# A change to a kernel

A Trainium2 kernel in raw Bass for eight cores. Each change is traced through the code before it is run; then its result is given, and at the end why.

## The inputs

From the reference program:

~~~python
kernel_name = 'mk_dlrm_tower_d1_rec_r8_d5b4e5'
~~~

The reference program's inputs, by name, type and shape, before any split over the cores:

~~~text
dense_ctx: float32 [2048, 16]
ids: int32 [2048, 32]
tbl_0: float32 [1000, 32]
tbl_1: float32 [1000, 32]
tbl_2: float32 [1000, 32]
tbl_3: float32 [125000, 32]
tbl_4: float32 [1000, 32]
tbl_5: float32 [125000, 32]
tbl_6: float32 [1000, 32]
tbl_7: float32 [12500, 32]
tbl_8: float32 [1000, 32]
tbl_9: float32 [125000, 32]
tbl_10: float32 [12500, 32]
tbl_11: float32 [12500, 32]
tbl_12: float32 [125000, 32]
tbl_13: float32 [1000, 32]
tbl_14: float32 [12500, 32]
tbl_15: float32 [125000, 32]
tbl_16: float32 [125000, 32]
tbl_17: float32 [12500, 32]
tbl_18: float32 [1250, 32]
tbl_19: float32 [125000, 32]
tbl_20: float32 [1250, 32]
tbl_21: float32 [12500, 32]
tbl_22: float32 [12500, 32]
tbl_23: float32 [1000, 32]
tbl_24: float32 [1250, 32]
tbl_25: float32 [1250, 32]
tbl_26: float32 [1000, 32]
tbl_27: float32 [1250, 32]
tbl_28: float32 [1000, 32]
tbl_29: float32 [1000, 32]
tbl_30: float32 [1250, 32]
tbl_31: float32 [1000, 32]
W_top1: float32 [145, 512]
b_top1: float32 [512]
W_top2: float32 [512, 256]
b_top2: float32 [256]
W_top3: float32 [256, 1]
L0_rec_W0: float32 [128, 1024]
L0_rec_b0: float32 [128]
L0_rec_W1: float32 [128, 2048]
L0_rec_b1: float32 [128]
L0_rec_W2: float32 [1, 2048]
L0_rec_b2: float32 [1]
~~~

## The kernel

This version passes the check below. Parts that the changes do not touch are left out, as marked.

~~~python
import numpy as np
import concourse.bass as bass
from concourse import mybir
from contextlib import ExitStack
F32 = mybir.dt.float32
F32R = mybir.dt.float32r
I32 = mybir.dt.int32
ALU = mybir.AluOpType
ACT = mybir.ActivationFunctionType
AX = mybir.AxisListType
CORES = 8
B, F, D = 2048 // CORES, 32, 32
O = 128
H = O // 2
DENSE, HID1, HID2 = 16, 512, 256
T = 512
SB = T // D
NQ = B // SB
QUAD = 4
NK = NQ // QUAD
REP = 128 // F
ROT_PAIRS = F // REP // 2
GATHERS = SB * F // 128
SHIFT_S, SHIFT_HALF = 4, F // 2
SHIFT0 = [t % 4 + SHIFT_HALF * (t // 4) for t in range(2 * ROT_PAIRS)]
ROT = 2 * ROT_PAIRS
W0_TILES, W1_TILES, W2_TILES = 4, 16, QUAD
W1_SPLIT = W1_TILES // 2 + 2
AHEAD = 2
PICKS = 2 + ROT // 2
LAYER1 = [("L1", u, half, 0) for u in range(ROT_PAIRS) for half in range(2)]
STREAM = LAYER1[0:4] + [("L0", 0, 0, 2)] + LAYER1[4:6] + [("L0", 1, 0, 2)] + LAYER1[6:8]
FIRST_STREAM = (LAYER1[0:4] + [("L0", 0, 0, 1), ("L0", 1, 0, 1)] + LAYER1[4:6] + [("L0", 0, 0, 2)] + LAYER1[6:8]
                + [("L0", 1, 0, 2)])
def forms_of(entry):
    kind, u, half, _ = entry
    return "split" if kind == "L1" and half == 1 and u >= 1 else "whole"
P_RING, PART_RING = 8, 4
X_RING, XG_RING, XQ_RING, XREP_RING, DIRECT_RING = 3, 4, 3, 2, 3
LOW_BACK = 2
AT_Z0, AT_Z1 = 3, 6
AT_H1LO, AT_DIRECT = 7, 7
AT_V = 7
AT_X_MAIN = {**{(q, 9): q + AHEAD for q in range(1, NQ - AHEAD)}, (0, 6): 1, (0, 11): 2}
AT_FIRST_Z0 = 7
Z2_PRODUCT, Z2_SUM, Z2_OUT = (1, 3), (1, 5), (1, 6)
WARM_UP = 10
TOP_LOAD_STEP = 2
XS_AT = {0: [3], 1: [6], 3: [8], 4: [9], 5: [10, 11], 6: [12], 7: [13], 8: [14], 9: [15]}
XS_LATE = {0: [4, 5], 1: [7]}
XQ_AT = {1: [0, 1, 2, 3, 4, 5], 2: [6, 7], 4: [8], 5: [9], 6: [10, 11], 7: [12], 8: [13], 9: [14], 10: [15]}
def gather_after(q, g):
    if q < QUAD:
        return None if q < 3 else 1 + g // 2
    n = (q - QUAD) * GATHERS + g
    return 2 + 7 * n // 8 if q < 2 * QUAD else 20 + 2 * (n - QUAD * GATHERS)
TO_HID1, TO_HID2, TO_Y = [(13, 9), (14, 1), (14, 2), (14, 3)], (15, 3), (15, 5)
HID1_OUT, HID2_OUT, Y_OUT = {(14, 3): (0, 1), (14, 7): (2, 3)}, (15, 6), (15, 7)
MLP_BLOCKS = [(0, 3 * QUAD * SB), (3 * QUAD * SB, B)]
LAST_B = MLP_BLOCKS[-1][1] - MLP_BLOCKS[-1][0]
class Slot:
    def __init__(self, entry, step, at):
        self.kind, self.u, self.half, ahead = entry
        self.split = forms_of(entry) == "split"
        self.step, self.at = step, at
        self.q = step + ahead
def all_slots():
    slots = [Slot(e, -1, u) for u, e in enumerate([("L0", 0, 0, 1), ("L0", 1, 0, 1)])]
    for q in range(NQ):
        stream = FIRST_STREAM if q == 0 else STREAM if q + AHEAD < NQ else LAYER1
        slots += [Slot(e, q, at) for at, e in enumerate(stream)]
    part = 0
    for n, x in enumerate(slots):
        x.n = n + 1
        part += x.split
        x.part = part
    return slots
SLOTS = all_slots()
STEPS = {q: [x for x in SLOTS if x.step == q] for q in range(-1, NQ)}
PARTS = [x for x in SLOTS if x.split]
FIRST_L1 = next(x.n for x in SLOTS if x.kind == "L1")
def slot_of(kind, q, u, half=0):
    return next(x for x in SLOTS if (x.kind, x.q, x.u, x.half) == (kind, q, u, half))
def last_of(kind, q):
    return [x for x in SLOTS if (x.kind, x.q) == (kind, q)][-1]
def windows(xs, q, first, rows):
    return bass.AP(tensor=xs.tensor, offset=xs.offset + (2 * F * q + first) * T,
                   ap=[[T, F], [SHIFT_S * T, REP], [1, rows * T]])
def scratch_rows(xs, q, n):
    return bass.AP(tensor=xs.tensor, offset=xs.offset + 2 * F * q * T + GATHERS * D * n,
                   ap=[[T, F], [F * T, 2], [1, GATHERS * D]])
def px_unit(q):
    return q if q < QUAD else QUAD - 1 + q // QUAD
def last_chunk(unit):
    return unit if unit < QUAD else QUAD * (unit - QUAD + 2) - 1
PX_AT = {(0, 5): 1, (0, 10): 2, (1, 6): 3, **{(QUAD * k - AHEAD, 8): QUAD - 1 + k for k in range(1, NK)}}
def build(nc, table, ids, dense_ctx, w0_d, w0x_d, w1_d, w2_d, bias_d, ones_d, pick_d,
          W_top1, b_top1, W_top2, b_top2, W_top3, out):
    ctx = ExitStack()
    with ctx:
        def sb(name, shape, dt=F32):
            return ctx.enter_context(nc.sbuf_tensor(name, shape, dt))
        def ps(name, shape):
            return ctx.enter_context(nc.psum_tensor(name, shape, F32))
        def sem(name):
            return ctx.enter_context(nc.semaphore(name))
        xs = nc.dram_tensor("x_scratch", (NQ, 2 * F, T), F32).ap()
        ids_t = sb("ids_t", [128, NQ * GATHERS + 1], I32)
        idx, base = ids_t[:, 0:NQ * GATHERS], ids_t[:, NQ * GATHERS:NQ * GATHERS + 1]
        XG = sb("XG", [128, XG_RING, GATHERS * D])
        XQ, XQrot = sb("XQ", [128, XQ_RING, T]), sb("XQrot", [128, T])
        xrep = sb("xrep", [128, XREP_RING, T])
        xrot = sb("xrot", [128, X_RING, ROT, T])
# ... lines 114 to 116 left out
        P = sb("P", [128, P_RING, 2, T])
        Phi, Plo = sb("Phi", [128, PART_RING, 2, T], F32R), sb("Plo", [128, PART_RING, 2, T], F32R)
        PX = sb("PX", [128, T])
# ... lines 120 to 123 left out
        Qp = sb("Qp", [128, T])
# ... lines 125 to 128 left out
        w0x_sum, w0x_low = sb("w0x_sum", [128, 4, 128]), sb("w0x_low", [128, 2, 128])
        W0xhi, W0xmix = sb("W0xhi", [128, 4, 128], F32R), sb("W0xmix", [128, 2, 128], F32R)
        W0f, W1f = sb("W0f", [128, W0_TILES, 128]), sb("W1f", [128, W1_TILES, 128])
        split_tiles = W1_TILES - W1_SPLIT
        W1hi, W1lo = sb("W1hi", [128, split_tiles, 128], F32R), sb("W1lo", [128, split_tiles, 128], F32R)
        W2hi, W2lo = sb("W2hi", [128, W2_TILES, 128], F32R), sb("W2lo", [128, W2_TILES, 128], F32R)
# ... lines 135 to 143 left out
        bt2_row, wt3_row = (w0x[0:n, r, 0:2, :].rearrange("p q n -> p (q n)") for r, n in ((0, 1), (1, LAST_B)))
        y, hid2_last = xrep[0:1, 0, 0:MLP_BLOCKS[0][1]], xrep[0:LAST_B, 1, 0:HID2]
        w0a, w0b = (hid1[:, 2 * n:2 * n + 2, :].rearrange("p k n -> p (k n)").rearrange("p (t n) -> p t n", n=128)
                    for n in range(2))
        w2 = hid2[:, :, :].rearrange("p k n -> p (k n)").rearrange("p (t n) -> p t n", n=128)
        pick = P[:, P_RING - 1, :, :].rearrange("p t n -> p (t n)").rearrange("p (k n) -> p k n", n=128)
        first_banks, last_banks = ps("first_banks", [128, 4, T]), ps("last_banks", [128, 4, T])
        pz1, pV = first_banks[:, 0:2, :], first_banks[:, 2:4, :]
        pz0, pM = last_banks[:, 0:2, :], last_banks[:, 2:4, :]
        def picked(k):
            banks, k = (first_banks, k) if k < QUAD else (last_banks, k - QUAD)
            return banks[:, :, GATHERS * D * k:GATHERS * D * k + GATHERS * D]
        def by_blocks(a):
            return a.rearrange("p (n c) -> p n c", n=REP)
        idx_loaded, idx_ready = sem("idx_loaded"), sem("idx_ready")
        w0_loaded, w0x_loaded, w2_loaded, bias_loaded = (sem("w0_loaded"), sem("w0x_loaded"), sem("w2_loaded"),
                                                         sem("bias_loaded"))
        top_loaded, w1f_loaded = sem("top_loaded"), sem("w1f_loaded")
        w2f_loaded, pick_loaded = sem("w2f_loaded"), sem("pick_loaded")
        pick_done, copied_a, copied_v, h_spread = (sem("pick_done"), sem("copied_a"), sem("copied_v"),
                                                   sem("h_spread"))
        w0_sum, w_hi, w_low_rows, w_lo, z2m_zero = (sem("w0_sum"), sem("w_hi"), sem("w_low_rows"), sem("w_lo"),
                                                    sem("z2m_zero"))
        xg_gathered = [sem(f"xg_gathered{r}") for r in range(XG_RING)]
        xs_written = [sem(f"xs_written{r}") for r in range(XG_RING)]
        xq_loaded = [sem(f"xq_loaded{r}") for r in range(XQ_RING)]
        xqrot_loaded = sem("xqrot_loaded")
        xrep_loaded = [sem(f"xrep_loaded{r}") for r in range(XREP_RING)]
        early_loaded = [sem(f"early_loaded{r}") for r in range(X_RING)]
        across_loaded = {q: sem(f"across_loaded{q}") for q in (1, 2)}
        late_loaded = [sem(f"late_loaded{r}") for r in range(X_RING)]
        h_made = sem("h_made")
        h_loaded = [sem(f"h_loaded{r}") for r in range(2)]
        made = sem("made")
        hi_ready, lo_ready, main_done = sem("hi_ready"), sem("lo_ready"), sem("main_done")
        px_made, pxhi_ready, pxlo_ready = sem("px_made"), sem("pxhi_ready"), sem("pxlo_ready")
# ... lines 180 to 187 left out
        TOP_LOADS = 10
        def gathered(q):
            return xg_gathered[q % XG_RING], 16 * GATHERS * (q // XG_RING + 1)
        def written(q):
            return xs_written[q % XG_RING], 16 * REP * (q // XG_RING + 1)
        def write_scratch(engine, q, parts):
            engine.wait_ge(*gathered(q))
            for n in parts:
                engine.dma_start(scratch_rows(xs, q, n), XG[F * n:F * n + F, q % XG_RING, :].unsqueeze(1)
                                 .broadcast_to([F, 2, GATHERS * D])).then_inc(xs_written[q % XG_RING], 16)
        def turn(q, ring):
            return 16 * (q // ring + 1)
        def turn_past_first(q, ring):
            return 16 * ((q + ring - 1) // ring)
        def hid1_psum(blk, m):
            first, end = MLP_BLOCKS[blk]
            n = end - first
            if blk == 0:
                return pM[:, m // 2, n * (m % 2):n * (m % 2) + n]
            return pM[:, m, 0:n] if m < 2 else pz0[:, m % 2, 0:n]
        block = ctx.enter_context(nc.Block())
        @block.sync
        def _(sp):
            def load_xrep(q):
                if q >= XREP_RING:
                    sp.wait_ge(made, last_of("L0", q - XREP_RING).n)
                    if q - XREP_RING < QUAD:
                        sp.wait_ge(px_made, q - XREP_RING + 1)
                sp.wait_ge(*written(q))
                sp.dma_start(xrep[:, q % XREP_RING, :], xs[q, 0:F, :].unsqueeze(1).broadcast_to([F, REP, T])
                             ).then_inc(xrep_loaded[q % XREP_RING], 16)
            def load_early(q):
                if q >= X_RING:
                    sp.wait_ge(made, slot_of("L1", q - X_RING, 1, 1).n)
                sp.wait_ge(*written(q))
                sp.dma_start(xrot[:, q % X_RING, 0:ROT // 2, :].rearrange("p r t -> p (r t)"),
                             windows(xs, q, SHIFT0[0], ROT // 2)).then_inc(early_loaded[q % X_RING], 16)
            def load_across(q):
                sp.wait_ge(*written(q))
                sp.dma_start(xrot[:, q % X_RING, ROT // 2, :], windows(xs, q, SHIFT0[ROT // 2], 1)).then_inc(across_loaded[q], 16)
            def load_late(q):
                if q >= X_RING:
                    sp.wait_ge(made, last_of("L1", q - X_RING).n)
                    if q - X_RING < QUAD:
                        sp.wait_ge(px_made, q - X_RING + 1)
                sp.wait_ge(*written(q))
                first = ROT // 2 + (q < X_RING)
                sp.dma_start(xrot[:, q % X_RING, first:ROT, :].rearrange("p r t -> p (r t)"),
                             windows(xs, q, SHIFT0[first], ROT - first)).then_inc(late_loaded[q % X_RING], 16)
            def load_xq(q):
                k, c = divmod(q, QUAD)
                rows = slice(F * c, F * c + F)
                if k >= XQ_RING:
                    sp.wait_ge(q_done, k - XQ_RING + 1)
                sp.wait_ge(*written(q))
                sp.dma_start(XQ[rows, k % XQ_RING, :], xs[q, 0:F, :]).then_inc(xq_loaded[k % XQ_RING], 16)
                if k >= 1:
                    if k >= 2:
                        sp.wait_ge(px_made, QUAD + k - 1)
                    sp.dma_start(XQrot[rows, :], xs[q, F // 2:F // 2 + F, :]).then_inc(xqrot_loaded, 16)
            def load_top(n):
                to, of = [(wt1[:, :], W_top1[0:128, :]),
                          (wtz[:, :], W_top1[128:129, :].broadcast_to([128, HID1])),
                          (wtd, W_top1[129:129 + DENSE, :]),
                          (denseT, dense_ctx),
                          (wt2[:, :, :], W_top2.rearrange("(k p) n -> p k n", p=128)),
                          (wt3[:, :, :], W_top3.rearrange("(k p) n -> p k n", p=128)),
                          (bt1[:, :], b_top1.rearrange("(m p) -> p m", p=128)),
                          (bt2[:, :], b_top2.rearrange("(m p) -> p m", p=128)),
                          (bt2_row, b_top2.rearrange("(o n) -> o n", o=1)),
                          (wt3_row, W_top3.rearrange("n o -> o n").broadcast_to([LAST_B, HID2]))][n]
                sp.dma_start(to, of, allow_slow_non_contiguous=True).then_inc(top_loaded, 16)
            sp.dma_start(ids_t[:, :], ids).then_inc(idx_loaded, 16)
            sp.dma_start(P[:, P_RING - 1, :, :].rearrange("p t n -> p (t n)"), pick_d).then_inc(pick_loaded, 16)
            write_scratch(sp, 0, range(REP))
            load_late(0)
            write_scratch(sp, 1, range(REP))
            load_xrep(1)
            load_early(1)
            load_across(1)
            write_scratch(sp, 2, range(REP))
            load_late(1)
            load_xrep(2)
            load_early(2)
            load_across(2)
            load_late(2)
            for q in range(NQ):
                for c in XS_AT.get(q, []):
                    write_scratch(sp, c, range(REP))
                for c in XQ_AT.get(q, []):
                    load_xq(c)
                if q + X_RING < NQ:
# ... lines 280 to 290 left out
            sp.dma_start(out[MLP_BLOCKS[1][0]:B, :], y_last[:, :]).then_inc(stored, 16)
            sp.wait_ge(stored, 16 * len(MLP_BLOCKS))
        @block.gpsimd
        def _(pool):
            def gather(q, g):
                if q == XG_RING and g == 0:
                    pool.wait_ge(pick_done, PICKS)
                if q >= XG_RING and g == 0:
                    pool.wait_ge(*written(q - XG_RING))
                after = gather_after(q, g)
                if after is not None:
                    pool.wait_ge(made, after)
                n = q * GATHERS + g
                nc.gpsimd.indirect_dma_start(XG[:, q % XG_RING, D * g:D * g + D], None, table,
                                             bass.IndirectOffsetOnAxis(ap=idx[:, n:n + 1], axis=0)
                                             ).then_inc(xg_gathered[q % XG_RING], 16)
            pool.wait_ge(idx_ready, 1)
            for q in range(NQ):
                for g in range(GATHERS):
                    gather(q, g)
        @block.vector
        def _(dve):
            def product(x):
                ring = x.n - 1
                if ring >= P_RING:
                    before = SLOTS[ring - P_RING]
                    if before.split:
                        dve.wait_ge(lo_ready, before.part)
                    else:
                        dve.wait_ge(main_done, before.n)
                pair = xrot[:, x.q % X_RING, 2 * x.u:2 * x.u + 2, :]
                if 2 * x.u >= ROT // 2:
                    dve.wait_ge(late_loaded[x.q % X_RING], turn(x.q, X_RING))
                    if x.q in across_loaded:
                        dve.wait_ge(across_loaded[x.q], 16)
                elif x.q == 0:
                    dve.wait_ge(copied_a, 3 + x.u)
                    dve.wait_ge(copied_v, 2)
                else:
                    dve.wait_ge(early_loaded[x.q % X_RING], turn_past_first(x.q, X_RING))
                if x.kind == "L1" and x.q == 0:
                    dve.wait_ge(h_spread, x.half + 1)
                    other = pV[:, x.half, :]
                elif x.kind == "L1":
                    dve.wait_ge(h_loaded[x.q % 2], 2 * turn_past_first(x.q, 2))
                    other = hrep[:, x.q % 2, x.half, :]
                else:
                    if x.q == 0:
                        dve.wait_ge(copied_a, 1)
                    else:
                        dve.wait_ge(xrep_loaded[x.q % XREP_RING], turn_past_first(x.q, XREP_RING))
                    other = xrep[:, x.q % XREP_RING, :]
                nc.vector.tensor_tensor(P[:, ring % P_RING, :, :], pair,
                                        other.unsqueeze(1).broadcast_to([128, 2, T]), ALU.mult).then_inc(made, 1)
            def low_part(x):
                if not x.split:
                    return
                dve.wait_ge(hi_ready, x.part)
                whole = P[:, (x.n - 1) % P_RING, :, :]
                r = (x.part - 1) % PART_RING
                nc.vector.tensor_tensor(Plo[:, r, :, :], whole, Phi[:, r, :, :].bitcast(F32),
                                        ALU.subtract).then_inc(lo_ready, 1)
            def px_product(unit):
                if unit >= 1:
                    dve.wait_ge(pxlo_ready, unit)
                if unit < QUAD:
                    if unit == 0:
                        dve.wait_ge(copied_a, 1)
                        dve.wait_ge(copied_v, 2)
                    else:
                        if unit in across_loaded:
                            dve.wait_ge(across_loaded[unit], 16)
                        else:
                            dve.wait_ge(late_loaded[unit % X_RING], turn(unit, X_RING))
                        dve.wait_ge(xrep_loaded[unit % XREP_RING], turn_past_first(unit, XREP_RING))
                    one = xrep[:, unit % XREP_RING, :]
                    other = xrot[:, unit % X_RING, ROT // 2, :]
                else:
                    k = unit - QUAD + 1
                    dve.wait_ge(xqrot_loaded, 16 * QUAD * k)
                    dve.wait_ge(xq_loaded[k % XQ_RING], QUAD * turn(k, XQ_RING))
                    one, other = XQ[:, k % XQ_RING, :], XQrot[:, :]
                nc.vector.tensor_tensor(PX[:, :], one, other, ALU.mult).then_inc(px_made, 1)
            def px_low(unit):
                dve.wait_ge(pxhi_ready, unit + 1)
                nc.vector.tensor_tensor(PXlo[:, unit % 2, :], PX[:, :], PXhi[:, unit % 2, :].bitcast(F32),
                                        ALU.subtract).then_inc(pxlo_ready, 1)
            def h1_low(q):
                dve.wait_ge(h1_ready, q + 1)
                nc.vector.tensor_tensor(h1[H:128, :], h1f, h1[0:H, :].bitcast(F32),
                                        ALU.subtract).then_inc(h1lo_ready, 1)
            def direct_sum(q):
                dve.wait_ge(z0_read, q + 1)
                dve.wait_ge(z1_read, q + 1)
                nc.vector.tensor_reduce(feat[:, SB * q:SB * q + SB],
                                        direct[:, q % DIRECT_RING, :].rearrange("p (b d) -> p b d", d=D),
                                        AX.X, ALU.add).then_inc(direct_used, 1)
            def z2_product(k):
                if k >= 1:
                    dve.wait_ge(z2_sum, k)
                dve.wait_ge(v_done, QUAD * (k + 1))
                dve.wait_ge(xq_loaded[k % XQ_RING], QUAD * turn(k, XQ_RING))
                nc.vector.tensor_tensor(Qp[:, :], pV[:, k % 2, :], XQ[:, k % XQ_RING, :], ALU.mult).then_inc(q_done, 1)
            dve.wait_ge(idx_loaded, 16)
            nc.vector.tensor_tensor(idx, idx, base.broadcast_to([128, NQ * GATHERS]), ALU.add).then_inc(idx_ready, 1)
            dve.wait_ge(w0_loaded, 16)
            nc.vector.tensor_tensor(W0f[:, :, :], w0a, w0b, ALU.add).then_inc(w0_sum, 1)
            dve.wait_ge(w0x_loaded, 16)
            nc.vector.tensor_tensor(w0x_sum[:, :, :], w0x[:, 0, :, :], w0x[:, 1, :, :], ALU.add).then_inc(w0_sum, 1)
            nc.vector.memset(ones_row[:, :], 1.0)
            nc.vector.memset(z2m[:, :, :, :, :], 0.0).then_inc(z2m_zero, 1)
            dve.wait_ge(w_hi, 1)
            nc.vector.tensor_tensor(w0x_low[:, :, :], w0x_sum[:, 0:2, :], W0xhi[:, 0:2, :].bitcast(F32),
                                    ALU.subtract).then_inc(w_low_rows, 1)
            dve.wait_ge(w_low_rows, 1)
            nc.vector.tensor_tensor(W0xmix[:, :, :], w0x_low[:, :, :], W0xhi[:, 2:4, :].bitcast(F32),
                                    ALU.add).then_inc(w_lo, 1)
            for k in range(QUAD, PICKS):
                dve.wait_ge(pick_done, PICKS)
                nc.vector.tensor_copy(by_blocks(xrot[:, 0, k - 1, :]), picked(k)).then_inc(copied_v, 1)
            for x in STEPS[-1]:
                product(x)
            px_product(0)
            px_low(0)
            dve.wait_ge(w_hi, 2)
            dve.wait_ge(w1f_loaded, 16)
            nc.vector.tensor_tensor(W1lo[:, :, :], W1f[:, W1_SPLIT:W1_TILES, :], W1hi[:, :, :].bitcast(F32),
                                    ALU.subtract).then_inc(w_lo, 1)
            dve.wait_ge(w_hi, 3)
            dve.wait_ge(w2_loaded, 16)
            nc.vector.tensor_tensor(W2lo[:, :, :], w2, W2hi[:, :, :].bitcast(F32), ALU.subtract).then_inc(w_lo, 1)
            order = [x for q in range(NQ) for x in STEPS[q]]
            behind = [None] * LOW_BACK + order
            for q in range(NQ):
                for x in STEPS[q]:
                    product(x)
                    back = behind[order.index(x)]
                    if back is not None:
                        low_part(back)
                    if (q, x.at) in PX_AT:
                        px_product(PX_AT[q, x.at])
                    if (q, x.at - 1) in PX_AT:
                        px_low(PX_AT[q, x.at - 1])
                    if q >= 1 and x.at == AT_H1LO:
                        h1_low(q - 1)
                    if q >= 1 and x.at == AT_DIRECT:
# ... lines 437 to 445 left out
            nc.vector.scalar_tensor_tensor(hid2_last, pz1[0:end - first, 0, 0:HID2], 0.0, wt3_row[:, :],
                                           ALU.max, ALU.mult).then_inc(y_terms, 1)
            dve.wait_ge(y_terms, 1)
            nc.vector.tensor_reduce(y_last[:, :], hid2_last, AX.X, ALU.add).then_inc(y_ready, 1)
        @block.scalar
        def _(act):
            def high_part(x):
                if not x.split:
                    return
                if x.part > PART_RING:
                    act.wait_ge(main_done, PARTS[x.part - 1 - PART_RING].n)
                act.wait_ge(made, x.n)
                whole = P[:, (x.n - 1) % P_RING, :, :]
                nc.scalar.copy(Phi[:, (x.part - 1) % PART_RING, :, :], whole).then_inc(hi_ready, 1)
            def px_high(unit):
                act.wait_ge(px_made, unit + 1)
                if unit >= 2:
                    act.wait_ge(z0_done, last_chunk(unit - 2) + 1)
                nc.scalar.copy(PXhi[:, unit % 2, :], PX[:, :]).then_inc(pxhi_ready, 1)
            def z0_out(q):
                act.wait_ge(z0_done, q + 1)
                if q == 1:
                    act.wait_ge(h_spread, 2)
                elif q >= 2:
                    act.wait_ge(h_loaded[(q - 1) % 2], 2 * turn_past_first(q - 1, 2))
                nc.scalar.activation(hT, pz0[0:H, q % 2, :], ACT.Relu,
                                     bias=b0t[0:H, :]).then_inc(h_made, 1)
                if q >= DIRECT_RING:
                    act.wait_ge(direct_used, q - DIRECT_RING + 1)
                nc.scalar.activation(direct[0:H, q % DIRECT_RING, :], pz0[H:128, q % 2, :], ACT.Relu,
                                     bias=b0t[H:128, :]).then_inc(z0_read, 1)
            def spread_h(q):
                act.wait_ge(h_made, q + 1)
                if q >= 2:
                    act.wait_ge(made, last_of("L1", q - 2).n)
                for half in range(2):
                    act.dma_start(hrep[:, q % 2, half, :], hT[F * half:F * half + F, :].unsqueeze(1)
                                  .broadcast_to([F, REP, T])).then_inc(h_loaded[q % 2], 16)
            def z1_out(q):
                act.wait_ge(main_done, last_of("L1", q).n)
                z = pz1[:, q % 2, :]
                if q >= 1:
                    act.wait_ge(v_done, q)
                if q + 1 < NQ:
                    nc.scalar.activation(h1[0:H, :], z[0:H, :], ACT.Relu, bias=b1t[0:H, :])
                nc.scalar.activation(h1f, z[0:H, :], ACT.Relu, bias=b1t[0:H, :]).then_inc(h1_ready, 1)
                nc.scalar.activation(direct[H:128, q % DIRECT_RING, :], z[H:128, :], ACT.Relu,
                                     bias=b1t[H:128, :]).then_inc(z1_read, 1)
            def z2_out(k):
                act.wait_ge(z2_sum, k + 1)
                if k == 0:
                    act.wait_ge(z2m_zero, 1)
                for b in range(REP):
                    rows = slice(D * b, D * b + D)
                    sums = pV[rows, k % 2, 0:SB // REP * QUAD].rearrange("p (n c) -> p c n", c=QUAD)
                    nc.scalar.activation(z2m[rows, k, :, :, b], sums, ACT.Relu, bias=b2t[rows, :]).then_inc(z2_ready, 1)
            act.dma_start(hid1[:, :, :].rearrange("p k n -> p (k n)"), w0_d).then_inc(w0_loaded, 16)
            act.dma_start(w0x[:, :, :, :].rearrange("p k t n -> p (k t n)"), w0x_d).then_inc(w0x_loaded, 16)
            act.dma_start(bias[:, :], bias_d).then_inc(bias_loaded, 16)
            act.dma_start(W1f[:, :, :], w1_d).then_inc(w1f_loaded, 16)
            act.dma_start(w2, w2_d).then_inc(w2_loaded, 16)
            act.dma_start(W2f[:, :], w2_d[0:H, W2_TILES - 1, :]).then_inc(w2f_loaded, 16)
            act.dma_start(ones[:, :], ones_d).then_inc(ones_loaded, 16)
            act.wait_ge(w0_sum, 2)
            nc.scalar.copy(W0xhi[:, :, :], w0x_sum[:, :, :]).then_inc(w_hi, 1)
            for k in range(QUAD):
                act.wait_ge(pick_done, QUAD)
                to = xrep[:, 0, :] if k == 0 else xrot[:, 0, k - 1, :]
                nc.scalar.copy(by_blocks(to), picked(k)).then_inc(copied_a, 1)
            act.wait_ge(w1f_loaded, 16)
            nc.scalar.copy(W1hi[:, :, :], W1f[:, W1_SPLIT:W1_TILES, :]).then_inc(w_hi, 1)
            px_high(0)
            act.wait_ge(bias_loaded, 16)
            z0_out(0)
            act.wait_ge(w2_loaded, 16)
            nc.scalar.copy(W2hi[:, :, :], w2).then_inc(w_hi, 1)
            def hid1_out(blk, parts=range(HID1 // 128)):
                first, end = MLP_BLOCKS[blk]
                for m in parts:
                    act.wait_ge(hid1_done, 4 * blk + (2 * (m // 2) + 2 if blk == 0 else m + 1))
                    nc.scalar.activation(hid1[:, m, first:end], hid1_psum(blk, m), ACT.Relu,
                                         bias=bt1[:, m:m + 1]).then_inc(hid1_act, 1)
            def hid2_out():
                first, end = MLP_BLOCKS[0]
                for m in range(HID2 // 128):
                    act.wait_ge(hid2_done, m + 1)
                    nc.scalar.activation(hid2[:, m, first:end], pM[:, m, 0:end - first], ACT.Relu,
                                         bias=bt2[:, m:m + 1]).then_inc(hid2_act, 1)
            def y_out():
                act.wait_ge(y_done, 1)
                nc.scalar.copy(y, pM[0:1, 0, 0:MLP_BLOCKS[0][1]]).then_inc(y_copied, 1)
            for q in range(NQ):
                for x in STEPS[q]:
                    high_part(x)
                    if (q, x.at) in PX_AT:
                        px_high(PX_AT[q, x.at])
                    if q < NQ - 1 and x.at == (AT_Z0 if q else AT_FIRST_Z0):
                        z0_out(q + 1)
                        spread_h(q + 1)
                    if q >= 1 and x.at == AT_Z1:
                        z1_out(q - 1)
# ... lines 547 to 559 left out
        def _(pe):
            def main(x):
                if x.kind == "L0":
                    acc, full_w = pz0[:, x.q % 2, :], W0f[:, 2 * x.u:2 * x.u + 2, :]
                    opens, closes = x.u == 0, False
                    if opens and x.q >= 2:
                        pe.wait_ge(z0_read, x.q - 1)
                else:
                    first = W1_TILES // 2 * x.half + 2 * x.u
                    acc, full_w = pz1[:, x.q % 2, :], W1f[:, first:first + 2, :]
                    split = slice(first - W1_SPLIT, first - W1_SPLIT + 2)
                    opens, closes = (x.u, x.half) == (0, 0), x is last_of("L1", x.q)
                    if opens and x.q >= 2:
                        pe.wait_ge(z1_read, x.q - 1)
                    if x.n == FIRST_L1:
                        pe.wait_ge(w1f_loaded, 16)
                if x.split:
                    r = (x.part - 1) % PART_RING
                    if x.part == 1:
                        pe.wait_ge(w_lo, 2)
                    hi_w, lo_w = W1hi[:, split, :], W1lo[:, split, :]
                    pe.wait_ge(hi_ready, x.part)
                    for t in range(2):
                        nc.tensor.matmul(acc, lo_w[:, t, :], Phi[:, r, t, :], start=opens and t == 0, stop=False)
                        nc.tensor.matmul(acc, hi_w[:, t, :], Phi[:, r, t, :], start=False, stop=False)
                    pe.wait_ge(lo_ready, x.part)
                    for t in range(2):
                        last = nc.tensor.matmul(acc, hi_w[:, t, :], Plo[:, r, t, :], start=False,
                                                stop=closes and t == 1)
                else:
                    pe.wait_ge(made, x.n)
                    for t in range(2):
                        last = nc.tensor.matmul(acc, full_w[:, t, :], P[:, (x.n - 1) % P_RING, t, :],
                                                start=opens and t == 0, stop=closes and t == 1)
                last.then_inc(main_done, 1)
            def x_main(q):
                pe.wait_ge(pxlo_ready, px_unit(q) + 1)
                acc, r = pz0[:, q % 2, :], px_unit(q) % 2
                rows, n = (slice(0, 128), 0) if q < QUAD else (slice(F * (q % QUAD), F * (q % QUAD) + F), 1)
                nc.tensor.matmul(acc, W0xmix[rows, n, :], PXhi[rows, r, :], start=False, stop=False)
                nc.tensor.matmul(acc, W0xhi[rows, n, :], PXlo[rows, r, :], start=False, stop=True).then_inc(z0_done, 1)
# ... lines 601 to 613 left out
            def layer2_sum(k):
                if k == 0:
                    pe.wait_ge(ones_loaded, 16)
                pe.wait_ge(q_done, k + 1)
                for n in range(SB // REP):
                    last = nc.tensor.matmul(pV[:, k % 2, QUAD * n:QUAD * n + QUAD], Qp[:, 128 * n:128 * n + 128],
                                            ones[:, :], start=True, stop=True)
                last.then_inc(z2_sum, 1)
            def to_hid1(blk, part=0):
# ... lines 623 to 625 left out
                def dense(m):
                    nc.tensor.matmul(hid1_psum(blk, m), wtd[:, 128 * m:128 * m + 128], denseT[:, first:end],
                                     start=True, stop=False)
                def features(m):
                    nc.tensor.matmul(hid1_psum(blk, m), wt1[:, 128 * m:128 * m + 128], feat[:, first:end],
                                     start=False, stop=False)
                def layer2_sums(m):
                    nc.tensor.matmul(hid1_psum(blk, m), wtz[:, 128 * m:128 * m + 128], z2,
                                     start=False, stop=True).then_inc(hid1_done, 1)
                pe.wait_ge(top_loaded, 16 * TOP_LOADS)
                if blk == 0:
                    pe.wait_ge(direct_used, end // SB)
                    pe.wait_ge(z2_ready, REP * quads.stop)
                    dense(part)
                    features(part)
                    layer2_sums(part)
                else:
# ... lines 643 to 654 left out
                    features(3)
                    pe.wait_ge(z2_ready, REP * quads.stop)
                    for m in range(HID1 // 128):
                        layer2_sums(m)
            def to_hid2():
                first, end = MLP_BLOCKS[0]
                for k in range(HID1 // 128):
                    pe.wait_ge(hid1_act, 4)
                    for m in range(HID2 // 128):
                        last = nc.tensor.matmul(pM[:, m, 0:end - first], wt2[:, k, 128 * m:128 * m + 128],
                                                hid1[:, k, first:end], start=k == 0, stop=k == 3)
                        if k == 3:
                            last.then_inc(hid2_done, 1)
            def to_y():
                first, end = MLP_BLOCKS[0]
                pe.wait_ge(hid2_act, 2)
                for k in range(HID2 // 128):
                    last = nc.tensor.matmul(pM[0:1, 0, 0:end - first], wt3[:, k, :], hid2[:, k, first:end],
                                            start=k == 0, stop=k == 1)
                last.then_inc(y_done, 1)
            def last_to_hid2():
                first, end = MLP_BLOCKS[1]
                sums = pz1[0:end - first, 0, 0:HID2]
                for k in range(HID1 // 128):
                    pe.wait_ge(hid1_act, 4 + k + 1)
                    last = nc.tensor.matmul(sums, hid1[:, k, first:end], wt2[:, k, :], start=False, stop=k == 3)
                last.then_inc(hid2_done, 1)
            pe.wait_ge(w0_sum, 1)
            for n in range(WARM_UP):
                nc.tensor.matmul(pz0[:, 1, :], W0f[:, 0, :], W0f[:, :, :].rearrange("p t n -> p (t n)"),
                                 start=True, stop=True)
            pe.wait_ge(pick_loaded, 16)
            pe.wait_ge(*gathered(0))
            for k in range(PICKS):
                for n in range(REP):
                    rows = slice(F * n, F * n + F)
                    last = nc.tensor.matmul(picked(k)[:, n, :], pick[rows, k, :], XG[rows, 0, :], start=True, stop=True)
                last.then_inc(pick_done, 1)
            pe.wait_ge(copied_v, 2)
            for x in STEPS[-1]:
                main(x)
            pe.wait_ge(w_lo, 1)
            x_main(0)
            pe.wait_ge(h_made, 1)
            for half in range(2):
                nc.tensor.matmul(pV[:, half, :], pick[0:H, PICKS + half, :], hT, start=True, stop=True).then_inc(h_spread, 1)
            for q in range(NQ):
                for x in STEPS[q]:
                    main(x)
                    if (q, x.at) in AT_X_MAIN:
                        x_main(AT_X_MAIN[q, x.at])
                    if q >= 1 and x.at == AT_V:
                        if q == 1:
                            pe.wait_ge(w_lo, 3)
                        layer2(q - 1)
                    if q >= QUAD and (q % QUAD, x.at) == Z2_SUM:
# ... lines 711 to 719 left out
def rotations():
    i, s = np.divmod(np.arange(128), REP)
    return (i[:, None] + np.array(SHIFT0)[None, :] + SHIFT_S * s[:, None]) % F
def laid_out(inputs):
# ... lines 724 to 731 left out
    pair = W0[:, f, across].T
    w0x = np.zeros((2, 4, 128, O), W0.dtype)
    for term, rows in enumerate((pair[:F // 2], pair[F // 2:])):
        for half in range(2):
            w0x[term, 2 * half, 128 // 2 * half:128 // 2 * (half + 1):REP] = rows
            for c in range(QUAD):
                w0x[term, 2 * half + 1, F * c + F // 2 * half:F * c + F // 2 * (half + 1)] = rows
    w1 = np.concatenate([W1[:, i + F * half, m].transpose(1, 2, 0) for half in range(2)], axis=1)
    pick = np.zeros((128, PICKS + 2, 128), np.float32)
    for k in range(PICKS):
        of = np.arange(128) // REP if k == 0 else m[:, k - 1]
        for n in range(REP):
            pick[F * n + of, k, np.arange(128)] = 1
    for half in range(2):
        pick[F * half + np.arange(128) // REP, PICKS + half, np.arange(128)] = 1
    w2 = np.zeros((128, W2_TILES, 128), W2.dtype)
    for c in range(QUAD):
# ... lines 749 to 760 left out
    base = np.broadcast_to(np.tile(first_row, REP).astype(ids.dtype)[:, None], (CORES, 128, 1))
# ... lines 762 to 765 left out
def kernel(**inputs):
# ... lines 767 to 770 left out
    d = {name: nc.dram_tensor("in_" + name, a.shape, mybir.dt.from_np(a.dtype), kind="ExternalInput").ap()
         for name, a in {**shared, **own[0]}.items()}
    out = nc.dram_tensor("y_out", (B, 1), F32, kind="ExternalOutput").ap()
# ... lines 774 to 779 left out
~~~

## The check

Each version is built for the chip and then run in the instruction-level simulator with its race detector on. The run must end, and the outputs must be finite and agree with the reference within bounds. A version can fail by a data race, a semaphore race, a deadlock, NaN or inf, wrong values, a read of memory that it has not written, or a refusal by the build. The simulator fills memory that was never written with NaN and refuses most reads of bytes that still belong to an earlier tile.

## Change 1, to the kernel above

~~~diff
--- before.py
+++ after.py
@@ -27,7 +27,9 @@
 W0_TILES, W1_TILES, W2_TILES = 4, 16, QUAD
 W1_SPLIT = W1_TILES // 2 + 2
 AHEAD = 2
-PICKS = 2 + ROT // 2
+PICKED = [None, 0, 1, ROT // 2, 2, 3]
+PICKS = len(PICKED)
+W = GATHERS * D
 LAYER1 = [("L1", u, half, 0) for u in range(ROT_PAIRS) for half in range(2)]
 STREAM = LAYER1[0:4] + [("L0", 0, 0, 2)] + LAYER1[4:6] + [("L0", 1, 0, 2)] + LAYER1[6:8]
 FIRST_STREAM = (LAYER1[0:4] + [("L0", 0, 0, 1), ("L0", 1, 0, 1)] + LAYER1[4:6] + [("L0", 0, 0, 2)] + LAYER1[6:8]
@@ -44,7 +46,8 @@
 AT_X_MAIN = {**{(q, 9): q + AHEAD for q in range(1, NQ - AHEAD)}, (0, 6): 1, (0, 11): 2}
 AT_FIRST_Z0 = 7
 Z2_PRODUCT, Z2_SUM, Z2_OUT = (1, 3), (1, 5), (1, 6)
-WARM_UP = 10
+WARM_UP, WARM_KEEP = 7, 1
+W1_PARTS, W2_PARTS = (0, 1), (0, 7)
 TOP_LOAD_STEP = 2
 XS_AT = {0: [3], 1: [6], 3: [8], 4: [9], 5: [10, 11], 6: [12], 7: [13], 8: [14], 9: [15]}
 XS_LATE = {0: [4, 5], 1: [7]}
@@ -147,21 +150,30 @@
                     for n in range(2))
         w2 = hid2[:, :, :].rearrange("p k n -> p (k n)").rearrange("p (t n) -> p t n", n=128)
         pick = P[:, P_RING - 1, :, :].rearrange("p t n -> p (t n)").rearrange("p (k n) -> p k n", n=128)
-        first_banks, last_banks = ps("first_banks", [128, 4, T]), ps("last_banks", [128, 4, T])
-        pz1, pV = first_banks[:, 0:2, :], first_banks[:, 2:4, :]
-        pz0, pM = last_banks[:, 0:2, :], last_banks[:, 2:4, :]
-        def picked(k):
-            banks, k = (first_banks, k) if k < QUAD else (last_banks, k - QUAD)
-            return banks[:, :, GATHERS * D * k:GATHERS * D * k + GATHERS * D]
+        pz0, picked_banks = ps("pz0", [128, 2, T]), ps("picked_banks", [128, 6, T])
+        pz1, pV, pM = (picked_banks[:, 2 * n:2 * n + 2, :] for n in range(3))
         def by_blocks(a):
             return a.rearrange("p (n c) -> p n c", n=REP)
+        def piece(k, n):
+            if k < QUAD:
+                return picked_banks[:, n, W * k:W * k + W]
+            return picked_banks[:, QUAD + n // 2, 2 * W * (n % 2) + W * (k - QUAD):2 * W * (n % 2) + W * (k - QUAD) + W]
+        second_banks = picked_banks[:, QUAD:6, :].rearrange("p b (n t c) -> p (b n) t c", n=2, c=W)
+        def picked(k):
+            return picked_banks[:, 0:REP, W * k:W * k + W] if k < QUAD else second_banks[:, :, k - QUAD, :]
+        def picked_pair(u):
+            if u == 0:
+                return picked_banks[:, 0:REP, W:3 * W].rearrange("p n (t c) -> p t n c", c=W)
+            return second_banks.rearrange("p n t c -> p t n c")
+        def copy_of(k):
+            return by_blocks(xrep[:, 0, :] if k == 0 else xrot[:, 0, PICKED[k], :])
         idx_loaded, idx_ready = sem("idx_loaded"), sem("idx_ready")
         w0_loaded, w0x_loaded, w2_loaded, bias_loaded = (sem("w0_loaded"), sem("w0x_loaded"), sem("w2_loaded"),
                                                          sem("bias_loaded"))
         top_loaded, w1f_loaded = sem("top_loaded"), sem("w1f_loaded")
         w2f_loaded, pick_loaded = sem("w2f_loaded"), sem("pick_loaded")
-        pick_done, copied_a, copied_v, h_spread = (sem("pick_done"), sem("copied_a"), sem("copied_v"),
-                                                   sem("h_spread"))
+        pick_done, pick_first, copied = sem("pick_done"), sem("pick_first"), sem("copied")
+        h_spread, warm_zero = sem("h_spread"), sem("warm_zero")
         w0_sum, w_hi, w_low_rows, w_lo, z2m_zero = (sem("w0_sum"), sem("w_hi"), sem("w_low_rows"), sem("w_lo"),
                                                     sem("z2m_zero"))
         xg_gathered = [sem(f"xg_gathered{r}") for r in range(XG_RING)]
@@ -258,18 +270,20 @@
                           (wt3_row, W_top3.rearrange("n o -> o n").broadcast_to([LAST_B, HID2]))][n]
                 sp.dma_start(to, of, allow_slow_non_contiguous=True).then_inc(top_loaded, 16)
             sp.dma_start(ids_t[:, :], ids).then_inc(idx_loaded, 16)
+            sp.wait_ge(idx_loaded, 16)
             sp.dma_start(P[:, P_RING - 1, :, :].rearrange("p t n -> p (t n)"), pick_d).then_inc(pick_loaded, 16)
             write_scratch(sp, 0, range(REP))
+            sp.dma_start(W1f[:, :, :], w1_d).then_inc(w1f_loaded, 16)
+            write_scratch(sp, 1, range(REP))
             load_late(0)
-            write_scratch(sp, 1, range(REP))
             load_xrep(1)
             load_early(1)
             load_across(1)
             write_scratch(sp, 2, range(REP))
-            load_late(1)
             load_xrep(2)
             load_early(2)
             load_across(2)
+            load_late(1)
             load_late(2)
             for q in range(NQ):
                 for c in XS_AT.get(q, []):
@@ -323,10 +337,12 @@
                     dve.wait_ge(late_loaded[x.q % X_RING], turn(x.q, X_RING))
                     if x.q in across_loaded:
                         dve.wait_ge(across_loaded[x.q], 16)
-                elif x.q == 0:
-                    dve.wait_ge(copied_a, 3 + x.u)
-                    dve.wait_ge(copied_v, 2)
-                else:
+                if x.q == 0:
+                    if x.kind == "L0":
+                        dve.wait_ge(pick_done, (3, PICKS)[x.u])
+                    else:
+                        dve.wait_ge(copied, (3, 5, PICKS, PICKS)[x.u])
+                elif 2 * x.u < ROT // 2:
                     dve.wait_ge(early_loaded[x.q % X_RING], turn_past_first(x.q, X_RING))
                 if x.kind == "L1" and x.q == 0:
                     dve.wait_ge(h_spread, x.half + 1)
@@ -335,11 +351,15 @@
                     dve.wait_ge(h_loaded[x.q % 2], 2 * turn_past_first(x.q, 2))
                     other = hrep[:, x.q % 2, x.half, :]
                 else:
+                    other = xrep[:, x.q % XREP_RING, :]
                     if x.q == 0:
-                        dve.wait_ge(copied_a, 1)
-                    else:
-                        dve.wait_ge(xrep_loaded[x.q % XREP_RING], turn_past_first(x.q, XREP_RING))
-                    other = xrep[:, x.q % XREP_RING, :]
+                        dve.wait_ge(copied, 1)
+                        nc.vector.tensor_tensor(P[:, ring % P_RING, :, :].rearrange("p t (n c) -> p t n c", n=REP),
+                                                picked_pair(x.u),
+                                                by_blocks(other).unsqueeze(1).broadcast_to([128, 2, REP, GATHERS * D]),
+                                                ALU.mult).then_inc(made, 1)
+                        return
+                    dve.wait_ge(xrep_loaded[x.q % XREP_RING], turn_past_first(x.q, XREP_RING))
                 nc.vector.tensor_tensor(P[:, ring % P_RING, :, :], pair,
                                         other.unsqueeze(1).broadcast_to([128, 2, T]), ALU.mult).then_inc(made, 1)
             def low_part(x):
@@ -355,14 +375,16 @@
                     dve.wait_ge(pxlo_ready, unit)
                 if unit < QUAD:
                     if unit == 0:
-                        dve.wait_ge(copied_a, 1)
-                        dve.wait_ge(copied_v, 2)
+                        dve.wait_ge(copied, 1)
+                        dve.wait_ge(pick_done, QUAD)
+                        nc.vector.tensor_tensor(by_blocks(PX[:, :]), by_blocks(xrep[:, 0, :]), picked(QUAD - 1),
+                                                ALU.mult).then_inc(px_made, 1)
+                        return
+                    if unit in across_loaded:
+                        dve.wait_ge(across_loaded[unit], 16)
                     else:
-                        if unit in across_loaded:
-                            dve.wait_ge(across_loaded[unit], 16)
-                        else:
-                            dve.wait_ge(late_loaded[unit % X_RING], turn(unit, X_RING))
-                        dve.wait_ge(xrep_loaded[unit % XREP_RING], turn_past_first(unit, XREP_RING))
+                        dve.wait_ge(late_loaded[unit % X_RING], turn(unit, X_RING))
+                    dve.wait_ge(xrep_loaded[unit % XREP_RING], turn_past_first(unit, XREP_RING))
                     one = xrep[:, unit % XREP_RING, :]
                     other = xrot[:, unit % X_RING, ROT // 2, :]
                 else:
@@ -391,6 +413,7 @@
                 dve.wait_ge(v_done, QUAD * (k + 1))
                 dve.wait_ge(xq_loaded[k % XQ_RING], QUAD * turn(k, XQ_RING))
                 nc.vector.tensor_tensor(Qp[:, :], pV[:, k % 2, :], XQ[:, k % XQ_RING, :], ALU.mult).then_inc(q_done, 1)
+            nc.vector.memset(Qp[:, :], 0.0).then_inc(warm_zero, 1)
             dve.wait_ge(idx_loaded, 16)
             nc.vector.tensor_tensor(idx, idx, base.broadcast_to([128, NQ * GATHERS]), ALU.add).then_inc(idx_ready, 1)
             dve.wait_ge(w0_loaded, 16)
@@ -405,20 +428,19 @@
             dve.wait_ge(w_low_rows, 1)
             nc.vector.tensor_tensor(W0xmix[:, :, :], w0x_low[:, :, :], W0xhi[:, 2:4, :].bitcast(F32),
                                     ALU.add).then_inc(w_lo, 1)
-            for k in range(QUAD, PICKS):
-                dve.wait_ge(pick_done, PICKS)
-                nc.vector.tensor_copy(by_blocks(xrot[:, 0, k - 1, :]), picked(k)).then_inc(copied_v, 1)
             for x in STEPS[-1]:
                 product(x)
             px_product(0)
             px_low(0)
-            dve.wait_ge(w_hi, 2)
-            dve.wait_ge(w1f_loaded, 16)
-            nc.vector.tensor_tensor(W1lo[:, :, :], W1f[:, W1_SPLIT:W1_TILES, :], W1hi[:, :, :].bitcast(F32),
-                                    ALU.subtract).then_inc(w_lo, 1)
-            dve.wait_ge(w_hi, 3)
-            dve.wait_ge(w2_loaded, 16)
-            nc.vector.tensor_tensor(W2lo[:, :, :], w2, W2hi[:, :, :].bitcast(F32), ALU.subtract).then_inc(w_lo, 1)
+            def w1_low():
+                dve.wait_ge(w_hi, 2)
+                dve.wait_ge(w1f_loaded, 16)
+                nc.vector.tensor_tensor(W1lo[:, :, :], W1f[:, W1_SPLIT:W1_TILES, :], W1hi[:, :, :].bitcast(F32),
+                                        ALU.subtract).then_inc(w_lo, 1)
+            def w2_low():
+                dve.wait_ge(w_hi, 3)
+                dve.wait_ge(w2_loaded, 16)
+                nc.vector.tensor_tensor(W2lo[:, :, :], w2, W2hi[:, :, :].bitcast(F32), ALU.subtract).then_inc(w_lo, 1)
             order = [x for q in range(NQ) for x in STEPS[q]]
             behind = [None] * LOW_BACK + order
             for q in range(NQ):
@@ -427,6 +449,10 @@
                     back = behind[order.index(x)]
                     if back is not None:
                         low_part(back)
+                    if (q, x.at) == W1_PARTS:
+                        w1_low()
+                    if (q, x.at) == W2_PARTS:
+                        w2_low()
                     if (q, x.at) in PX_AT:
                         px_product(PX_AT[q, x.at])
                     if (q, x.at - 1) in PX_AT:
@@ -499,26 +525,26 @@
                     rows = slice(D * b, D * b + D)
                     sums = pV[rows, k % 2, 0:SB // REP * QUAD].rearrange("p (n c) -> p c n", c=QUAD)
                     nc.scalar.activation(z2m[rows, k, :, :, b], sums, ACT.Relu, bias=b2t[rows, :]).then_inc(z2_ready, 1)
+            act.wait_ge(idx_loaded, 16)
             act.dma_start(hid1[:, :, :].rearrange("p k n -> p (k n)"), w0_d).then_inc(w0_loaded, 16)
             act.dma_start(w0x[:, :, :, :].rearrange("p k t n -> p (k t n)"), w0x_d).then_inc(w0x_loaded, 16)
             act.dma_start(bias[:, :], bias_d).then_inc(bias_loaded, 16)
-            act.dma_start(W1f[:, :, :], w1_d).then_inc(w1f_loaded, 16)
+            act.wait_ge(w0_sum, 2)
+            nc.scalar.copy(W0xhi[:, :, :], w0x_sum[:, :, :]).then_inc(w_hi, 1)
+            for k in (0, 1, 2, 4, 5, 3):
+                act.wait_ge(pick_done, k + 1 if k < QUAD else PICKS)
+                nc.scalar.copy(copy_of(k), picked(k)).then_inc(copied, 1)
+            px_high(0)
+            act.wait_ge(bias_loaded, 16)
+            z0_out(0)
+            act.wait_ge(w1f_loaded, 16)
+            nc.scalar.copy(W1hi[:, :, :], W1f[:, W1_SPLIT:W1_TILES, :]).then_inc(w_hi, 1)
             act.dma_start(w2, w2_d).then_inc(w2_loaded, 16)
             act.dma_start(W2f[:, :], w2_d[0:H, W2_TILES - 1, :]).then_inc(w2f_loaded, 16)
             act.dma_start(ones[:, :], ones_d).then_inc(ones_loaded, 16)
-            act.wait_ge(w0_sum, 2)
-            nc.scalar.copy(W0xhi[:, :, :], w0x_sum[:, :, :]).then_inc(w_hi, 1)
-            for k in range(QUAD):
-                act.wait_ge(pick_done, QUAD)
-                to = xrep[:, 0, :] if k == 0 else xrot[:, 0, k - 1, :]
-                nc.scalar.copy(by_blocks(to), picked(k)).then_inc(copied_a, 1)
-            act.wait_ge(w1f_loaded, 16)
-            nc.scalar.copy(W1hi[:, :, :], W1f[:, W1_SPLIT:W1_TILES, :]).then_inc(w_hi, 1)
-            px_high(0)
-            act.wait_ge(bias_loaded, 16)
-            z0_out(0)
-            act.wait_ge(w2_loaded, 16)
-            nc.scalar.copy(W2hi[:, :, :], w2).then_inc(w_hi, 1)
+            def w2_high():
+                act.wait_ge(w2_loaded, 16)
+                nc.scalar.copy(W2hi[:, :, :], w2).then_inc(w_hi, 1)
             def hid1_out(blk, parts=range(HID1 // 128)):
                 first, end = MLP_BLOCKS[blk]
                 for m in parts:
@@ -537,6 +563,8 @@
             for q in range(NQ):
                 for x in STEPS[q]:
                     high_part(x)
+                    if (q, x.at) == W2_PARTS:
+                        w2_high()
                     if (q, x.at) in PX_AT:
                         px_high(PX_AT[q, x.at])
                     if q < NQ - 1 and x.at == (AT_Z0 if q else AT_FIRST_Z0):
@@ -679,22 +707,33 @@
                     pe.wait_ge(hid1_act, 4 + k + 1)
                     last = nc.tensor.matmul(sums, hid1[:, k, first:end], wt2[:, k, :], start=False, stop=k == 3)
                 last.then_inc(hid2_done, 1)
-            pe.wait_ge(w0_sum, 1)
-            for n in range(WARM_UP):
-                nc.tensor.matmul(pz0[:, 1, :], W0f[:, 0, :], W0f[:, :, :].rearrange("p t n -> p (t n)"),
-                                 start=True, stop=True)
+            def keep_warm(count):
+                for n in range(count):
+                    nc.tensor.matmul(pz0[:, 1, :], Qp[:, 0:128], Qp[:, :], start=True, stop=True)
+            pe.wait_ge(warm_zero, 1)
+            keep_warm(WARM_UP)
             pe.wait_ge(pick_loaded, 16)
             pe.wait_ge(*gathered(0))
-            for k in range(PICKS):
+            def pick_one(k, n):
+                rows = slice(F * n, F * n + F)
+                return nc.tensor.matmul(piece(k, n), pick[rows, k, :], XG[rows, 0, :], start=True, stop=True)
+            for k in range(QUAD):
                 for n in range(REP):
-                    rows = slice(F * n, F * n + F)
-                    last = nc.tensor.matmul(picked(k)[:, n, :], pick[rows, k, :], XG[rows, 0, :], start=True, stop=True)
+                    last = pick_one(k, n)
                 last.then_inc(pick_done, 1)
-            pe.wait_ge(copied_v, 2)
+            for first in range(2):
+                if first == 1:
+                    pe.wait_ge(pick_first, 2)
+                for n in (first, first + 2):
+                    pick_one(QUAD, n)
+                    pick_one(QUAD + 1, n).then_inc(pick_done if first else pick_first, 1)
+            pe.wait_ge(w0_sum, 1)
             for x in STEPS[-1]:
                 main(x)
             pe.wait_ge(w_lo, 1)
             x_main(0)
+            keep_warm(WARM_KEEP)
+            pe.wait_ge(copied, PICKS)
             pe.wait_ge(h_made, 1)
             for half in range(2):
                 nc.tensor.matmul(pV[:, half, :], pick[0:H, PICKS + half, :], hT, start=True, stop=True).then_inc(h_spread, 1)
@@ -739,7 +778,7 @@
     w1 = np.concatenate([W1[:, i + F * half, m].transpose(1, 2, 0) for half in range(2)], axis=1)
     pick = np.zeros((128, PICKS + 2, 128), np.float32)
     for k in range(PICKS):
-        of = np.arange(128) // REP if k == 0 else m[:, k - 1]
+        of = np.arange(128) // REP if k == 0 else m[:, PICKED[k]]
         for n in range(REP):
             pick[F * n + of, k, np.arange(128)] = 1
     for half in range(2):
~~~

### Trace

1. The diff, in order.
- `PICKED`, `PICKS`, `W`: PICKS stays 6, W is 128.
- `WARM_UP, WARM_KEEP = 7, 1`; `W1_PARTS`, `W2_PARTS` name points in the step 0 stream.
- PSUM tiles become `pz0` (2 banks) and `picked_banks` (6 banks: pz1 = 0-1, pV = 2-3, pM = 4-5), with views `piece`, `picked`, `picked_pair`; `copy_of` gives the copies' destinations in `xrep` and `xrot`.
- `copied_a`/`copied_v` become `copied`; `pick_first` and `warm_zero` are new.
- SP: wait on `idx_loaded`, W1f load moved here, `load_late` moved.
- DVE `product`/`px_product`: the q = 0 forms read PSUM directly. Qp memset; copies removed; `w1_low`, `w2_low` moved into step 0.
- ACT: copies in order 0,1,2,4,5,3 with per-k waits; W1hi, w2 loads and `w2_high` moved.
- PE: warm-up from Qp, new pick order, `pe.wait_ge(copied, PICKS)`.
- Host `pick` uses `PICKED[k]`.

2. Constants. F = D = 32, SB = 16, NQ = 16, REP = 4, ROT = 8, GATHERS = 4. `pick` holds PICKS + 2 = 8 blocks of 128, which is 1024 = 2*T. PSUM: 2 + 6 = 8 banks of 2 KiB, which fits.

3. Does the index map agree? k=1..5 pick rotations 0, 1, 4, 2, 3, both on the host and in `copy_of`. `load_late(0)` starts at 4 + 1 = 5, so rotations 0..4 come from copies and 5..7 from the DMA. `picked_pair(0)` covers columns 128:384, which is k=1,2 (rotations 0,1). `picked_pair(1)` is k=4,5 (rotations 2,3). L0 pair u uses rotations 2u and 2u+1, so both match. `px_product(0)` uses `picked(3)`, rotation 4 = ROT//2. Every name has the right bytes.

4. Are views and pieces the same addresses? `piece(4, n)` is bank 4 + n//2, column 256*(n%2). `second_banks` merges b (step 512) and n (step 256) into four blocks of step 256; n = 3 gives 768 = bank 5, column 256. Equal. Each DVE operand has three free dims, and each `tensor_tensor` takes one PSUM input, so the one-PSUM-input rule in the Trainium skill "PSUM — Partial Sum Buffer" is kept.

5. Do the counts close? `pick_done` reaches 4 after k=0..3, then n=1 and n=3 add 2, giving 6. `pick_first` gets 2 from n=0 and n=2, and PE waits for 2. `copied` reaches 6. L1 q=0 waits copied 3 (k=0,1,2) for u=0, 5 for u=1, and 6 for u=2,3, whose even rotation 4 is the k=3 copy; `late_loaded` still covers 5..7. `w_hi` order is W0xhi, W1hi, W2hi, and `w_lo` is mix, W1lo, W2lo, matching the waits 1, 2, 3.

6. Can the moved blocks deadlock? `w1_low` on DVE at (0,1) waits w_hi 2, which ACT raises after `z0_out(0)`. That needs z0_done 1, from `x_main(0)`, which needs w_lo 1 and pxlo_ready 1, both earlier on DVE. PE's first split slot is at = 3 and waits w_lo 2, raised at (0,1). At (0,7) DVE makes n = 10 before `w2_low`; ACT's `high_part` needs made 10, then `w2_high` raises w_hi to 3. PE needs w_lo 3 only at q = 1. No cycle.

7. Is Qp read before it is written, or overwritten too soon? The memset raises `warm_zero` and PE waits for it. `keep_warm(1)` writes pz0 bank 1, used next by q=1's L0 with start set, in PE order. `z2_product` overwrites Qp only after v_done 4, which PE raises after those matmuls. This closes.

8. Do h_spread's matmuls into pV (banks 2,3) overwrite picks still being read? PE waits copied 6, so ACT has finished. DVE's reads of `picked` end before pxlo_ready 1, which `x_main(0)` waited for. This closes. The pick block in P slot 7 is overwritten by n = 8, after n = 4 waited h_spread 2. This closes too.

9. PE against PE: row tiles n write separate banks for k < 4. For k = 4,5, n = 0 and 1 share bank 4, hence the split by `pick_first`, with n=0,2 before n=1,3. This closes.

10. Are PE writes kept off banks being read? PE issues k=0..3, with `piece(k, n)` = bank n, columns 128k. All four k write banks 0-3 on all 128 partitions, and PE has no wait between them. ACT's first copy is `act.wait_ge(pick_done, k + 1 if k < QUAD else PICKS)`, which for k=0 is pick_done >= 1, and it reads `picked_banks[:, 0:REP, 0:128]`, i.e. banks 0-3. At pick_done = 1, PE still has k=1, 2 and 3 to write, each into those banks. Nothing orders the copy of k=0 against the matmuls of k=1. Before the change ACT waited `pick_done, QUAD`, and DVE waited PICKS for the other four banks; ACT's QUAD wait before its first copy is gone.

11. Does any other line close it? The `w0_sum` wait and W0xhi copy come first on ACT, but PE's pick waits on `pick_loaded` and `gathered(0)`, unrelated to them. The columns are disjoint, so values are not mixed by address. The Trainium skill page "PSUM — Partial Sum Buffer" says that two engines in one bank and quadrant collide even at different addresses, reads against reads included, and that accesses should be guarded by bank.

12. More of the same. DVE's `product` for L0 u=0 waits pick_done 3 and copied 1, then reads banks 0-3 while PE may write k=3 there and ACT copies k=1 from there. `px_product(0)` reads banks 0-3 beside ACT's copies of k=2 or 3. L0 u=1 reads banks 4,5 at pick_done 6 together with ACT's copies of k=4,5. Elsewhere the kernel keeps bank discipline: `hid1_out` waits `2 * (m // 2) + 2` for block 0 because two m share a bank.

13. Weighing. Indices, counts, lifetimes and semaphore order all close. What remains is the unordered sharing of PSUM banks 0-3 between PE writes and ACT/DVE reads, and of banks 0-5 between ACT and DVE reads. Addresses are disjoint, so values should survive if only bytes are compared; a check by bank meets the fault at the first pick copy. The forecast is a PSUM bank conflict, reported as a data race.

Verdict before the run: it fails with a data race (chance of passing: 32 in 100).

### Result

The version failed with a data race.

~~~text
PsumBankConflict: PSUM bank conflict (core 0): Activation READ(picked_banks) and the earlier PE WRITE(picked_banks) both use PSUM bank 2, partitions 0-31, and nothing orders them: the earlier instruction is PE instruction #20 and engine Activation is only synchronized with PE instructions through #11.
Prior Instruction I-1979 :  PE Matmult out=[dt.float32@picked_banks_set+384:[[3072, 128], [1, 128]]] in=[dt.float32@XG_set:[[512, 32], [1, 128]], dt.float32@P_set+7552:[[8192, 32], [1, 128]]] start_tensor_calc=True stop_tensor_calc=True tile_size=(32, 128) tile_position=(0, 0) 
Current Instruction I-1519 : ACT TensorCopy wait:S[pick_done]>=1 out=[dt.float32@xrep_set:[[1024, 128], [1, 512]]] in=[dt.float32@picked_banks_set:[[3072, 128], [512, 4], [1, 128]]]  update:S[copied]++1
~~~

## Trying a fix

Steps 10 and 12 found this. ACT's first copy waits `pick_done` >= 1, reached by PE #11 after seven warm-ups and four picks; PE #20 is k=3, n=0, column 384 of `picked_banks` bank 0, PSUM bank 2. Readers need exclusive turns too, including step 12's ACT and DVE pairs.

~~~diff
--- before.py
+++ after.py
@@ -340,7 +340,7 @@
                 if x.q == 0:
                     if x.kind == "L0":
-                        dve.wait_ge(pick_done, (3, PICKS)[x.u])
+                        dve.wait_ge(pick_done, (QUAD, PICKS)[x.u])
                     else:
-                        dve.wait_ge(copied, (3, 5, PICKS, PICKS)[x.u])
+                        dve.wait_ge(copied, (3, PICKS, PICKS, PICKS)[x.u])
                 elif 2 * x.u < ROT // 2:
                     dve.wait_ge(early_loaded[x.q % X_RING], turn_past_first(x.q, X_RING))
@@ -354,5 +354,5 @@
                     other = xrep[:, x.q % XREP_RING, :]
                     if x.q == 0:
-                        dve.wait_ge(copied, 1)
+                        dve.wait_ge(copied, (QUAD, PICKS)[x.u])
                         nc.vector.tensor_tensor(P[:, ring % P_RING, :, :].rearrange("p t (n c) -> p t n c", n=REP),
                                                 picked_pair(x.u),
@@ -532,6 +532,6 @@
             act.wait_ge(w0_sum, 2)
             nc.scalar.copy(W0xhi[:, :, :], w0x_sum[:, :, :]).then_inc(w_hi, 1)
-            for k in (0, 1, 2, 4, 5, 3):
-                act.wait_ge(pick_done, k + 1 if k < QUAD else PICKS)
+            for k in range(PICKS):
+                act.wait_ge(pick_done, QUAD if k < QUAD else PICKS)
                 nc.scalar.copy(copy_of(k), picked(k)).then_inc(copied, 1)
             px_high(0)
~~~

Banks 0-3 now pass from PE after k=3 to ACT for four copies, then to DVE; banks 4 and 5 follow with counts 6 and 6. `px_product(0)` comes after the count of 4 on DVE. The reordered copies make `copied` 6 the right count for rotations 2 and 3. PE waits for neither reader before finishing the picks, so no cycle appears. The main risk is a second fault in the moved loads or in left-out lines. Chance of passing: 80 in 100.

The patched version passed the check.

The pass confirms that turns by bank remove the conflict; it was not run on a chip. The patch cures the fault: ACT reads banks 0-3 only after `pick_done` 4, and DVE's L0 products wait for `copied` 4 and 6. Given up are copies that start while PE still picks into the same banks, and DVE reads beside ACT's copies of the same banks; the first four copies may still run beside PE's picks of k=4 and 5, which are in other banks. The DVE waits were not tested alone. `px_product(0)` still states `copied` 1 and relies on the earlier products' waits.

## Why change 1 failed

The case is decided by the rule in the Trainium skill page "PSUM — Partial Sum Buffer": accesses by two engines to one bank and quadrant need an order, even at disjoint columns.

The old kernel was protected by `pick_done, QUAD` on ACT and `pick_done, PICKS` on DVE, with separate bank sets for the two engines' copies. By the skill page a chip is harmed when the accesses overlap: an error and wrong data (not run).

The trace in hindsight. The forecast was right, by the right cause: step 10 decided it, with step 11's bank rule.

Three slips, all harmless. Step 4, "Each DVE operand has three free dims": `px_product(0)` uses `by_blocks` and `picked(QUAD - 1)`, two free dims each. Step 5, "u=2,3, whose even rotation 4": that is u=2 only; u=3 takes rotations 6 and 7. Step 13, "Addresses are disjoint": that holds for PE's later picks against the copy of k=0, but not for the ACT/DVE read pairs, since L0 u=0 reads the same k=1 columns that ACT copies; two reads leave the bytes in PSUM unchanged, though on a chip colliding readers can get wrong data.

The result settles that the detector works by bank for a PE write against an ACT read, the point step 13 left conditional. The ACT/DVE read pairs of step 12 are not in the message and were not run alone; the patched version orders them all.

Step 7's reliance on `v_done` touches left-out lines of `layer2`.

To carry over. When a wait on several PSUM matmuls is split into per-piece waits, check that the pieces lie in different banks or in different 32-partition quadrants, since disjoint columns of one bank and quadrant still need an order between engines, reads against reads included.
